# A change to a kernel

A Trainium2 kernel in Tile for eight cores. Each change is traced through the code before it is run; then its result is given, and at the end why.

## The inputs

From the reference program:

~~~python
kernel_name = 'mk_macaron_d2_jaxref_r8_199578'
~~~

The reference program's inputs, by name, type and shape, before any split over the cores:

~~~text
L0_attn_x: bfloat16 [8, 512, 128]
L0_attn_Wq: bfloat16 [128, 128]
L0_attn_Wk: bfloat16 [128, 128]
L0_attn_Wv: bfloat16 [128, 128]
L0_attn_Wo: bfloat16 [128, 128]
L0_attn_gamma: bfloat16 [128]
L0_attn_beta: bfloat16 [128]
L0_ffn_U1: bfloat16 [128, 32]
L0_ffn_V1: bfloat16 [32, 512]
L0_ffn_b1: bfloat16 [512]
L0_ffn_U2: bfloat16 [512, 32]
L0_ffn_V2: bfloat16 [32, 128]
L0_ffn_b2: bfloat16 [128]
L1_attn_Wq: bfloat16 [256, 128]
L1_attn_Wk: bfloat16 [256, 128]
L1_attn_Wv: bfloat16 [1024, 128]
L1_attn_Wo: bfloat16 [128, 1024]
L1_ffn_router_w: bfloat16 [8, 128]
L1_ffn_router_bias: bfloat16 [8]
L1_ffn_sw1: bfloat16 [128, 256]
L1_ffn_sw3: bfloat16 [128, 256]
L1_ffn_sw2: bfloat16 [256, 128]
L1_ffn_ew1: bfloat16 [8, 128, 128]
L1_ffn_ew2: bfloat16 [8, 128, 128]
~~~

## The kernel

This version passes the check below. Parts that the changes do not touch are left out, as marked.

~~~python
import numpy as np
import ml_dtypes
import concourse.bass as bass
from concourse import mybir
BF = mybir.dt.bfloat16
F32 = mybir.dt.float32
AF = mybir.ActivationFunctionType
OP = mybir.AluOpType
AX = mybir.AxisListType
P = 128
def input_shard_spec():
    return {"L0_attn_x": (("core_a", "core_b", "hbm"), None, None)}
TAIL = {"V": 125.0, "A": 155.0, "T": 190.0, "G": 130.0, "D": 1900.0}
def dve(n, psum=False, mode=1, ptr=0):
    return ((62 if psum else 66) + n / mode) / 0.96 + 60 * ptr
def act(n, psum=True, ptr=0):
    return n / 1.2 + (51 if psum else 93) + 93 * ptr
def pe(*ns):
    return sum(max(27.0, n / 1.95) for n in ns)
class PS:
    def __init__(self, tag, shape, dt):
        self.tag, self.shape, self.dt, self.t = tag, shape, dt, None
    def __getitem__(self, k):
        return self.t[k]
def base(k):
    if isinstance(k, PS):
        return k
    if isinstance(k, tuple):
        for z in k:
            b = base(z)
            if b is not None:
                return b
    return None
class Op:
    __slots__ = ("eng", "dur", "fn", "r", "w", "preds", "succs", "n", "prio", "end", "ndep", "tab", "bias")
class Sched:
    def __init__(self, slots, alloc):
        self.ops = []
        self.keep = []
        self.lastw, self.readers = {}, {}
        self.slots = slots
        self.alloc = alloc
        self.free = {e: 0.0 for e in TAIL}
        self.done = {}
        self.tab = None
        self.slot_free = {t: [0.0] * n for t, n in slots.items()}
        self.ps_left = {}
    def key(self, k):
        if isinstance(k, (PS, str, int)):
            return k
        if isinstance(k, tuple):
            return tuple(self.key(z) for z in k)
        self.keep.append(k)
        return ("id", id(k))
    def op(self, eng, dur, fn, r=(), w=(), tab=None, bias=0.0):
        o = Op()
        o.eng, o.dur, o.fn, o.tab, o.bias = eng, dur, fn, tab, bias
        o.r, o.w = [self.key(k) for k in r], [self.key(k) for k in w]
        o.preds, o.succs, o.n, o.end = set(), [], len(self.ops), None
        for k in o.r:
            if k in self.lastw:
                o.preds.add(self.lastw[k])
        for k in o.w:
            if k in self.lastw:
                o.preds.add(self.lastw[k])
            for q in self.readers.get(k, ()):
                o.preds.add(q)
        o.preds.discard(o)
        for k in o.r:
            self.readers.setdefault(k, []).append(o)
        for k in o.w:
            self.lastw[k] = o
            self.readers[k] = []
        for k in {base(z) for z in o.r + o.w} - {None}:
            self.ps_left[k] = self.ps_left.get(k, 0) + 1
        self.ops.append(o)
        return o
    @staticmethod
    def _tail(p, e):
        if p.eng == e == "T":
            return 0.0
        return TAIL["V" if p.eng == "VA" else p.eng]
    def run(self):
        ops = [o for o in self.ops if o.end is None]
        for o in ops:
            o.succs = []
        for o in ops:
            for p in o.preds:
                if p.end is None:
                    p.succs.append(o)
        for o in reversed(ops):
            o.prio = o.dur if not isinstance(o.dur, dict) else min(o.dur.values())
            o.prio += max((s.prio + self._tail(o, s.eng) for s in o.succs), default=0.0)
        for o in ops:
            o.ndep = sum(1 for p in o.preds if p.end is None)
        ready = [o for o in ops if o.ndep == 0]
        left = len(ops)
        while left:
            best = None
            cands = []
            for o in ready:
                engs = o.dur if isinstance(o.dur, dict) else {o.eng: o.dur}
                for e, d in engs.items():
                    t = 0.0
                    for p in o.preds:
                        t = max(t, p.end + self._tail(p, e))
                    k = next((b for b in map(base, o.w) if b is not None and b.t is None), None)
                    if k is not None:
                        fr = self.slot_free[k.tag]
                        if not fr:
                            continue
                        t = max(t, min(fr))
                    d2 = d
                    if e == "A" and o.tab is not None and self.tab is not None and self.tab not in o.tab:
                        t = max(t, self.free[e] + 1283)
                    s = max(t, self.free[e])
                    cands.append((s, o, e, d2))
            if not cands:
                raise RuntimeError("scheduler is stuck")
            smin = min(c[0] for c in cands)
            win = [c for c in cands if c[0] <= smin + 40]
            s, o, e, d = max(win, key=lambda c: (c[1].prio + c[1].bias - (200 if c[2] != "V" and isinstance(c[1].dur, dict) else 0), -c[1].n))
            for k in map(base, o.w):
                if k is not None and k.t is None:
                    fr = self.slot_free[k.tag]
                    fr.remove(min(fr))
                    k.t = self.alloc(k)
            if o.tab is not None and e == "A":
                if self.tab is None or self.tab not in o.tab:
                    self.tab = o.tab[0]
            o.fn(e) if isinstance(o.dur, dict) else o.fn()
            o.eng = e
            o.end = s + d
            self.free[e] = o.end
            for k in {base(z) for z in o.r + o.w} - {None}:
                self.ps_left[k] -= 1
                if self.ps_left[k] == 0:
                    self.slot_free[k.tag].append(o.end + TAIL[e])
            ready.remove(o)
            left -= 1
            for q in o.succs:
                q.ndep -= 1
                if q.ndep == 0:
                    ready.append(q)
def kernel(tc, ins, outs):
    from contextlib import ExitStack
    with ExitStack() as st:
        _body(tc, ins, outs, st)
def _body(tc, ins, outs, st):
    nc = tc.nc
    out = outs[0]
    cst = st.enter_context(tc.sbuf_pool(name="cst", bufs=1))
    slots = {"big": 2, "s": 4, "pt": 8, "qx": 5, "hh": 3, "hg": 3, "y": 3, "yT": 3, "fh": 4, "fsq": 2, "fu": 2, "ft": 2}
    pools = {t: st.enter_context((tc.psum_pool if t in ("big", "s") else tc.sbuf_pool)(name="p" + t, bufs=n)) for t, n in slots.items()}
    cnt = [0]
    def alloc(k):
        cnt[0] += 1
        return pools[k.tag].tile(k.shape, k.dt, name=f"{k.tag}{cnt[0]}", tag=k.tag)
    S = Sched(slots, alloc)
    op = S.op
    def sb(shape, dt=BF, name="t"):
        cnt[0] += 1
        return cst.tile(shape, dt, name=f"{name}_{cnt[0]}")
    mm = nc.tensor.matmul
    V, A, G = nc.vector, nc.scalar, nc.gpsimd
    def dma(dst, src, ns=100.0):
        op("D", ns, lambda: nc.sync.dma_start(out=dst[:] if not isinstance(dst, bass.AP) else dst, in_=src), w=[dst])
    def const_bf(arr, name, ns):
        t = nc.inline_tensor(np.ascontiguousarray(arr.astype(ml_dtypes.bfloat16)), name=name)
        s = sb(list(arr.shape), BF, name)
        dma(s, t[:], ns)
        return s
    def load(name, shape, ap, ns=100.0):
        t = sb(shape, BF, "w_" + name)
        dma(t, ap, ns)
        return t
    def memset(t, ap, val, ns=150.0, key=None):
        op("G", ns, lambda: G.memset(ap, val), w=[key if key is not None else t])
    x0 = []
    for i in range(4):
        x0.append(load(f"x{i}", [P, P], ins["L0_attn_x"][0, i * P:(i + 1) * P, :], 180))
    ident_np = np.eye(P, dtype=np.float32)
    triu_np = np.triu(np.ones((P, P), np.float32))
    hm0 = np.zeros((P, 16, P), np.float32)
    hm1 = np.zeros((P, 8, P), np.float32)
    for p in range(P):
        hm0[p, p // 8, :] = 1.0
        hm1[p, p // 16, :] = 1.0
    ident_t = const_bf(ident_np, "cid", 180)
    ident = ident_t[:]
    U1 = load("U1", [P, 32], ins["L0_ffn_U1"][:, :])
# ... lines 192 to 208 left out
    memset(gb, gb[:], 0.0, 240)
    op("D", 60, lambda: nc.sync.dma_start(out=gb[0:1, 0, :], in_=ins["L0_attn_gamma"].rearrange("(o d) -> o d", o=1)), w=[gb])
    op("D", 60, lambda: nc.sync.dma_start(out=gb[0:1, 1, :], in_=ins["L0_attn_beta"].rearrange("(o d) -> o d", o=1)), w=[gb])
    hm0s = const_bf(hm0, "hm0", 1450)
    rw = load("rw", [8, P], ins["L1_ffn_router_w"][:, :])
    rb = load("rb", [P, 8], ins["L1_ffn_router_bias"].rearrange("(o d) -> o d", o=1).broadcast_to([P, 8]))
    sw1 = load("sw1", [P, 256], ins["L1_ffn_sw1"][:, :], 180)
# ... lines 216 to 220 left out
    W1k = load("W1k", [P, 2, P], ins["L1_attn_Wk"].rearrange("(c p) d -> p c d", p=P), 360)
    W1v = load("W1v", [P, 8, P], ins["L1_attn_Wv"].rearrange("(c p) d -> p c d", p=P), 1450)
    W1o = load("W1o", [P, 8, P], ins["L1_attn_Wo"].rearrange("d (c p) -> d c p", p=P), 800)
    hm1s = const_bf(hm1, "hm1", 720)
    triu16_t = const_bf(16.0 * triu_np, "ctr", 180)
    triu16 = triu16_t[:]
    def tr(dst_ps, src):
        nc.tensor.transpose(dst_ps, src, ident[: src.shape[0], : src.shape[0]])
    def copy(dst, dkey, src, skey, n, psum=True, mode=1, bias=0.0):
        def f(e):
            d = dst() if callable(dst) else dst
            if e == "V":
                V.tensor_copy(d, src())
            else:
                A.copy(d, src())
        op("VA", {"V": dve(n, psum, mode), "A": act(n, psum)}, f, r=[skey], w=[dkey], bias=bias)
    ln_n = [0]
    def layernorm(x, xkey, dst, dkey):
        k = ln_n[0]
        ln_n[0] += 1
        mv, rs = sb([P, 2], F32, "mv"), sb([P, 1], F32, "rs")
        op("V", dve(P), lambda: V.bn_stats(bst[:, k, 0:6], x), r=[xkey, "bst"], w=[("bst", k)])
        op("V", 80, lambda: V.bn_aggr(mv[:], bst[:, k, :]), r=[("bst", k)], w=[mv])
        op("G", 505, lambda: G.tensor_tensor(rs[:], mv[:, 1:2], nhalf[:], op=OP.pow), r=[mv, nhalf], w=[rs])
        op("V", dve(P, ptr=1) - 10, lambda: V.tensor_scalar(dst, x, mv[:, 0:1], rs[:], op0=OP.subtract, op1=OP.mult),
           r=[xkey, mv, rs], w=[dkey])
    def ln_T(x, xkey):
        xn = sb([P, P], BF, "xn")
        layernorm(x, xkey, xn[:], xn)
        ps = PS("s", [P, P], BF)
        op("T", pe(P), lambda: tr(ps[:], xn[:]), r=[xn, ident_t], w=[ps])
        xT = sb([P, P], BF, "xT")
        copy(xT[:], xT, lambda: ps[:], ps, P, True, 2)
        return xT
# ... lines 255 to 263 left out
    def f_u2():
        for c in range(4):
            tr(pu2[:, c, :], U2[:, c, :])
# ... lines 267 to 275 left out
    op("V", dve(512, True), lambda: V.tensor_scalar(FW2[:], pw2[:], 0.5, None, op0=OP.mult), r=[pw2], w=[FW2])
    FW2h = sb([P, 4, P])
    op("G", 900, lambda: G.tensor_scalar(FW2h[:], FW2[:], 0.5, None, op0=OP.mult), r=[FW2], w=[FW2h])
    b2h = sb([P, P])
    op("G", 492, lambda: G.tensor_scalar(b2h[:], b2r[:], 0.5, None, op0=OP.mult), r=[b2r], w=[b2h])
    GT, GE, EX = "gelu_tanh", "gelu", "exp"
    fence = {}
    def ffn0_tile(x, xkey, native, tab_fence_out):
        xT = ln_T(x, xkey)
        ps = PS("s", [P, 4, P], F32)
        def f1():
            for c in range(4):
                mm(ps[:, c, :], FW1[:, c * P:(c + 1) * P], xT[:], start=True, stop=False)
                mm(ps[:, c, :], b1r[:, c * P:(c + 1) * P], onesb[:], start=False, stop=True)
        op("T", pe(*[P] * 8), f1, r=[xT, FW1, b1r, onesb], w=[ps])
        h = PS("fh", [P, 4, P], BF)
        if native:
            op("A", act(512), lambda: A.activation(h[:], ps[:], AF.Gelu_apprx_tanh), r=[ps], w=[h] + tab_fence_out, tab=(GT,))
        else:
            sq, u, t = PS("fsq", [P, 512], BF), PS("fu", [P, 512], F32), PS("ft", [P, 512], BF)
            flat = lambda: ps[:].rearrange("p a b -> p (a b)")
            op("A", act(512), lambda: A.activation(sq[:], flat(), AF.Square), r=[ps], w=[sq])
            op("V", dve(512), lambda: V.scalar_tensor_tensor(u[:], sq[:], 1.0 / 0.044715, flat(), op0=OP.add, op1=OP.mult), r=[sq, ps], w=[u])
            op("A", act(512, False), lambda: A.activation(t[:], u[:], AF.Tanh, scale=0.044715 * float(np.sqrt(2.0 / np.pi))),
               r=[u], w=[t], tab=(EX, GE, GT))
            op("V", dve(512), lambda: V.scalar_tensor_tensor(h[:].rearrange("p a b -> p (a b)"), t[:], 1.0, flat(), op0=OP.add, op1=OP.mult),
               r=[t, ps], w=[h])
        fw2 = FW2 if native else FW2h
        po = PS("s", [P, P], F32)
        def f2():
            for c in range(4):
                mm(po[:], h[:, c, :], fw2[:, c, :], start=(c == 0), stop=False)
            mm(po[:], onesb[:], b2h[:], start=False, stop=True)
        op("T", pe(*[P] * 5), f2, r=[h, fw2, b2h, onesb], w=[po])
        xo = sb([P, P], F32, "x")
        op("V", dve(P), lambda: V.tensor_tensor(xo[:], po[:], x, op=OP.add), r=[po, xkey], w=[xo])
        return xo
    x1 = [ffn0_tile(x0[i][:], x0[i], True, [("g0", i)]) for i in range(4)]
    w4 = sb([P, 4, P])
    pw = PS("s", [P, 4, P], BF)
    def f_w4():
        for c, w in enumerate(qkvo):
            tr(pw[:, c, :], w[:])
# ... lines 319 to 328 left out
    op("G", 400, lambda: G.tensor_copy(betb[:], gT[:, 1:2].broadcast_to([P, P])), r=[gT], w=[betb])
    WoG = sb([P, P])
    op("G", 574, lambda: G.tensor_scalar(WoG[:], w4[:, 3, :], gT[:, 0:1], None, op0=OP.mult), r=[w4, gT], w=[WoG])
# ... lines 332 to 334 left out
    copy(bWo[:], bWo, lambda: psb[:], psb, P)
    va = [sb([P, 16, 9], BF, "va0") for _ in range(4)]
    kT = [sb([P, P], BF, "kT") for _ in range(4)]
    qx = [PS("qx", [P, 16, P], BF) for _ in range(4)]
    xb = [sb([P, P], F32, "xb") for _ in range(4)]
    for i in range(4):
        memset(va[i], va[i][:, :, 8:9], 1.0, 60, key=(va[i], 1))
    mx = sb([P, 32], BF, "mx")
    def qkv0(i):
        xT = ln_T(x1[i][:], x1[i])
        pq = PS("s", [P, 3, P], F32)
        def f():
            mm(pq[:, 0, :], w4[:, 0, :], xT[:], start=True, stop=True)
            mm(pq[:, 1, :], w4[:, 1, :], xT[:], start=True, stop=True)
            mm(pq[:, 2, :], xT[:], w4[:, 2, :], start=True, stop=True)
        op("T", pe(P, P, P), f, r=[xT, w4], w=[pq])
        sq = sb([P, 2, P], BF, "sq")
        op("A", act(256), lambda: A.activation(sq[:], pq[:, 0:2, :], AF.Square), r=[pq], w=[sq])
        pn = PS("s", [P, 32], F32)
        def fn():
            for c in range(2):
                mm(pn[:, 16 * c:16 * c + 16], sq[:, c, :], hm0s[:, :, 0], start=True, stop=True)
        op("T", pe(16, 16), fn, r=[sq, hm0s], w=[pn])
        if i == 0:
            op("V", dve(32), lambda: V.tensor_copy(mx[:], pn[:]), r=[pn], w=["mx"])
        else:
            op("V", dve(32), lambda: V.tensor_tensor(mx[:], mx[:], pn[:], op=OP.max), r=[pn, "mx"], w=["mx"])
        q = sb([P, P], BF, "q")
        copy(q[:], q, lambda: pq[:, 0, :], pq, P)
        copy(kT[i][:], kT[i], lambda: pq[:, 1, :], pq, P)
        op("V", dve(2048, mode=2), lambda: V.tensor_tensor(qx[i][:], q[:, None, :].broadcast_to([P, 16, P]), hm0s[:], op=OP.mult),
           r=[q, hm0s], w=[qx[i]])
        copy(va[i][:, :, 0:8], (va[i], 0), lambda: pq[:, 2, :].rearrange("p (d h) -> p h d", h=16), pq, P)
        op("G", 409, lambda: G.tensor_tensor(xb[i][:], x1[i][:], bWo[:], op=OP.add), r=[x1[i], bWo], w=[xb[i]])
# ... lines 369 to 371 left out
    SAFE = 60.0
    mx2, mprod = sb([16, 2], F32, "mx2"), sb([16, 1], BF, "mprod")
    bnd, safe = sb([1, 1], F32, "bnd"), sb([1, 1], mybir.dt.int32, "safe")
# ... lines 375 to 379 left out
    op("V", dve(256), lambda: V.tensor_reduce(mx2[:], pt1[:], axis=AX.X, op=OP.max), r=[pt1], w=[mx2])
    op("V", 75, lambda: V.tensor_tensor(mprod[:], mx2[:, 0:1], mx2[:, 1:2], op=OP.mult), r=[mx2], w=[mprod])
    op("T", 200, lambda: tr(pt2[:], mprod[:]), r=[mprod, ident_t], w=[pt2])
    op("V", 90, lambda: V.tensor_reduce(bnd[:], pt2[:], axis=AX.X, op=OP.max), r=[pt2], w=[bnd])
    op("V", 75, lambda: V.tensor_scalar(safe[:], bnd[:], (SAFE / sc) ** 2, None, op0=OP.is_le), r=[bnd], w=[safe])
    osb = [sb([P, 16, 8], F32, "o") for i in range(4)]
    x2 = [sb([P, P], F32, "x") for i in range(4)]
    def attn0(i):
        o = osb[i]
        av = PS("s", [P, 16, 9], F32)
        for g in range(4):
            pT = PS("pt", [P, 4, 512], BF)
            for j0 in range(0, i + 1, 2):
                m = min(2, i + 1 - j0)
                sps = PS("big", [P, 2, 512], F32)
                def f(sps=sps, m=m, j0=j0, g=g):
                    for jj in range(m):
                        mm(sps[:, jj, :], kT[j0 + jj][:], qx[i][:, 4 * g:4 * g + 4, :].rearrange("p r t -> p (r t)"),
                           start=True, stop=True)
                op("T", pe(*[512] * m), f, r=[kT[j0 + jj] for jj in range(m)] + [qx[i]], w=[sps])
                op("A", act(512 * m), lambda pT=pT, sps=sps, j0=j0, m=m: A.activation(pT[:, j0:j0 + m, :], sps[:, :m, :], AF.Exp, scale=sc),
                   r=[sps] + [("g0", k) for k in range(4)], w=[(pT, j0)] + ([("pd", pT)] if j0 + m == i + 1 else []) + [("ex", i, g, j0)],
                   tab=(EX,))
            dg = lambda pT=pT: pT[:, i, :].rearrange("p (r t) -> p r t", r=4)
            op("G", 579, lambda dg=dg: G.affine_select(dg(), dg(), pattern=[[0, 4], [1, P]], compare_op=OP.is_ge, fill=0.0,
                                                       base=0, channel_multiplier=-1), w=[("pd", pT)])
            def fa(pT=pT, g=g):
                for r in range(4):
                    h = 4 * g + r
                    for j in range(i + 1):
                        mm(av[:, h, :], pT[:, j, r * P:(r + 1) * P], va[j][:, h, :], start=(j == 0), stop=(j == i))
            op("T", 28 * 4 * (i + 1), fa,
               r=[(pT, j0) for j0 in range(0, i + 1, 2)] + [("pd", pT)] + [(va[j], z) for j in range(i + 1) for z in (0, 1)], w=[av])
        rec = sb([P, 16, 1], F32, "rec")
        op("V", 165, lambda: V.reciprocal(rec[:], av[:, :, 8:9]), r=[av], w=[rec])
        op("V", dve(P), lambda: V.tensor_tensor(o[:], av[:, :, 0:8], rec[:].broadcast_to([P, 16, 8]), op=OP.mult), r=[av, rec], w=[o])
    NEAR = 2
    xkeep, fb = [], {}
    def true_max_attention():
        f = lambda shape, dt, n: cst.tile(shape, dt, name="fb_" + n)
        scr, pb, pTs = f([P, 512], F32, "scr"), f([P, 512], BF, "pb"), f([P, 4, P], BF, "pT")
        m1, r1 = f([P, 1], F32, "m1"), f([P, 1], F32, "r1")
        of, xn = [f([P, 16, 8], F32, f"o{i}") for i in range(4)], f([P, P], BF, "xn")
        st6, mv, rs = f([P, 9], F32, "st"), f([P, 2], F32, "mv"), f([P, 1], F32, "rs")
        xT = f([P, P], BF, "xT")
        pst = lambda tag, shape, dt: alloc(PS(tag, shape, dt))
        G.memset(st6[:, 6:8], 0.0)
        G.memset(st6[:, 8:9], 128e-5)
        with tc.For_i(0, 16) as hd:
            for i in range(4):
                n = (i + 1) * P
                ps = pst("s", [P, 512], F32)
                for j in range(i + 1):
                    mm(ps[:, j * P:(j + 1) * P], qx[i][:, bass.ds(hd, 1), :].rearrange("p o t -> p (o t)"), kT[j][:], start=True, stop=True)
                V.tensor_copy(scr[:, :n], ps[:, :n])
                G.affine_select(scr[:, n - P:n], scr[:, n - P:n], pattern=[[-1, P]], compare_op=OP.is_ge, fill=-3.0e38,
                                base=0, channel_multiplier=1)
                V.tensor_reduce(m1[:], scr[:, :n], axis=AX.X, op=OP.max)
                V.tensor_scalar(scr[:, :n], scr[:, :n], m1[:], None, op0=OP.subtract)
                A.activation(pb[:, :n], scr[:, :n], AF.Exp, scale=sc)
                pt = pst("s", [P, 4, P], BF)
                for j in range(i + 1):
                    tr(pt[:, j, :], pb[:, j * P:(j + 1) * P])
                V.tensor_copy(pTs[:, :i + 1, :], pt[:, :i + 1, :])
                pa = pst("s", [P, 9], F32)
                for j in range(i + 1):
                    mm(pa[:], pTs[:, j, :], va[j][:, bass.ds(hd, 1), :].rearrange("p o d -> p (o d)"), start=(j == 0), stop=(j == i))
                V.reciprocal(r1[:], pa[:, 8:9])
                V.tensor_scalar(of[i][:, bass.ds(hd, 1), :].rearrange("p o d -> p (o d)"), pa[:, 0:8], r1[:], None, op0=OP.mult)
        for i in range(4):
            ov = of[i][:].rearrange("p h d -> p (h d)")
            V.bn_stats(st6[:, 0:6], ov)
            V.bn_aggr(mv[:], st6[:])
            G.tensor_tensor(rs[:], mv[:, 1:2], nhalf[:], op=OP.pow)
            V.tensor_scalar(xn[:], ov, mv[:, 0:1], rs[:], op0=OP.subtract, op1=OP.mult)
            pt = pst("s", [P, P], BF)
            tr(pt[:], xn[:])
            V.tensor_copy(xT[:], pt[:])
            yp = pst("s", [P, P], F32)
            mm(yp[:], xT[:], WoG[:], start=True, stop=True)
            V.tensor_tensor(xb[i][:], yp[:], xb[i][:], op=OP.add)
        G.memset(WoG[:], 0.0)
        for i in range(4):
            if i < NEAR:
                G.memset(osb[i][:], 0.0)
            else:
                G.memset(qx[i][:], 0.0)
    def post0(i):
        o = osb[i]
        oT = ln_T(o[:].rearrange("p h d -> p (h d)"), o)
        yp = PS("s", [P, P], F32)
        op("T", pe(P), lambda: mm(yp[:], oT[:], WoG[:], start=True, stop=True), r=[oT, WoG], w=[yp])
        xo = x2[i]
        op("V", dve(P), lambda: V.tensor_tensor(xo[:], yp[:], xb[i][:], op=OP.add), r=[yp, xb[i]], w=[xo])
    for i in range(NEAR):
        attn0(i)
    with tc.manual_schedule():
        S.run()
    flag = nc.values_load(safe[:], min_val=0, max_val=1, skip_runtime_bounds_check_because="is_le yields 0 or 1")
    with tc.If(flag == 0, preferred_fallthrough_block=False):
        true_max_attention()
    for i in range(NEAR, 4):
        attn0(i)
    for i in range(4):
        post0(i)
    exps = [("ex", i, g, j0) for i in range(4) for g in range(4) for j0 in range(0, i + 1, 2)]
    x3 = [ffn0_tile(x2[i][:], x2[i], False, []) for i in range(4)]
    def wT(src, n, name):
        dst = sb([P, n, P], BF, name)
        keys = []
        for a in range(0, n, 4):
            m = min(4, n - a)
            ps = PS("s", [P, 4, P], BF)
            def f(ps=ps, a=a, m=m):
                for c in range(m):
                    tr(ps[:, c, :], src[:, a + c, :])
            op("T", pe(*[P] * m), f, r=[src, ident_t], w=[ps])
            copy(dst[:, a:a + m, :], (dst, a), lambda ps=ps, m=m: ps[:, :m, :], ps, P * m, True, 2)
            keys.append((dst, a))
        return dst, keys
# ... lines 500 to 504 left out
    op("G", 200, lambda: G.tensor_scalar(rb2[:], rb[:], 2.0, None, op0=OP.mult), r=[rb], w=[rb2])
# ... lines 506 to 510 left out
        xT = ln_T(x, xkey)
# ... lines 512 to 514 left out
        def f():
            for k in range(2):
                mm(pa[:, k * P:(k + 1) * P], sw1[:, k * P:(k + 1) * P], xT[:], start=True, stop=True)
            for k in range(2):
                mm(pa[:, (2 + k) * P:(3 + k) * P], sw3[:, k * P:(k + 1) * P], xT[:], start=True, stop=True)
# ... lines 520 to 523 left out
        op("V", 70, lambda: V.tensor_scalar(s2[:], th8[:], 1.0, None, op0=OP.add), r=[th8], w=[s2])
        op("V", 75, lambda: V.scalar_tensor_tensor(sel2[:], th8[:], 1.0, rb2[:], op0=OP.add, op1=OP.add), r=[th8, rb2], w=[sel2])
        op("V", 77, lambda: V.max(m8[:], sel2[:]), r=[sel2], w=[m8])
        sm, den = sb([P, 8], F32), sb([P, 1], F32)
        op("V", 200, lambda: V.scalar_tensor_tensor(sm[:], sel2[:], m8[:, 1:2], s2[:], op0=OP.is_ge, op1=OP.mult, accum_out=den[:]),
           r=[sel2, m8, s2], w=[sm, den])
        d2, hf, rr, gm = sb([P, 1], F32), sb([P, 1], F32), sb([P, 1], F32), sb([P, 8], F32)
        op("V", 70, lambda: V.tensor_scalar(d2[:], den[:], 2e-9, None, op0=OP.add), r=[den], w=[d2])
        op("V", 70, lambda: V.tensor_scalar(hf[:], den[:], 2e-9, 0.5, op0=OP.is_le, op1=OP.mult), r=[den], w=[hf])
        op("V", 75, lambda: V.reciprocal(rr[:], d2[:]), r=[d2], w=[rr])
        op("V", 195, lambda: V.tensor_scalar(gm[:], sel2[:], m8[:, 1:2], hf[:], op0=OP.is_ge, op1=OP.mult), r=[sel2, m8, hf], w=[gm])
        g = sb([P, 8], BF, "g")
        op("V", 140, lambda: V.scalar_tensor_tensor(g[:], sm[:], rr[:], gm[:], op0=OP.mult, op1=OP.max), r=[sm, rr, gm], w=[g])
# ... lines 537 to 539 left out
        op("V", dve(256), lambda: V.scalar_tensor_tensor(si[:], th[:], 1.0, pa[:, 0:2 * P], op0=OP.add, op1=OP.mult), r=[th, pa], w=[si])
        op("V", dve(256), lambda: V.scalar_tensor_tensor(sh[:].rearrange("p a b -> p (a b)"), si[:], 0.5, pa[:, 2 * P:4 * P], op0=OP.mult, op1=OP.mult),
           r=[si, pa], w=[sh])
# ... lines 543 to 548 left out
        hh, hg = PS("hh", [P, 8, P], BF), PS("hg", [P, 8, P], BF)
# ... lines 550 to 554 left out
        op("V", dve(1024), lambda: V.tensor_tensor(hg[:], pg[:], hh[:], op=OP.mult), r=[pg, hh], w=[hg])
# ... lines 556 to 562 left out
        op("V", dve(P), lambda: V.scalar_tensor_tensor(xo, po[:], 0.5, x, op0=OP.mult, op1=OP.add), r=[po, xkey], w=[xokey])
    x4 = []
    for i in range(4):
        xo = sb([P, P], F32, "x")
        moe_tile(x3[i][:], x3[i], xo[:], xo, exps)
        x4.append(xo)
    qx1 = [PS("qx", [P, 16, P], BF) for _ in range(4)]
    kT1 = [sb([P, 2, P], BF, "kT1") for _ in range(4)]
    va1 = [sb([P, 16, 65], BF, "va1") for _ in range(4)]
    for i in range(4):
        memset(va1[i], va1[i][:, :, 64:65], 1.0, 60, key=(va1[i], 2))
    def qkv1(i):
        xT = ln_T(x4[i][:], x4[i])
        pq = PS("s", [P, 4, P], F32)
        def f():
            for c in range(2):
                mm(pq[:, c, :], W1qT[:, c, :], xT[:], start=True, stop=True)
                mm(pq[:, 2 + c, :], W1kT[:, c, :], xT[:], start=True, stop=True)
        op("T", pe(*[P] * 4), f, r=[xT] + kq + kk, w=[pq])
        q = sb([P, 2, P], BF, "q1")
        copy(q[:], q, lambda: pq[:, 0:2, :], pq, 256)
        copy(kT1[i][:], kT1[i], lambda: pq[:, 2:4, :], pq, 256)
        for c in range(2):
            op("V", dve(1024, mode=2),
               lambda c=c: V.tensor_tensor(qx1[i][:, 8 * c:8 * c + 8, :], q[:, c, None, :].broadcast_to([P, 8, P]), hm1s[:], op=OP.mult),
               r=[q, hm1s], w=[(qx1[i], c)])
        for c in range(2):
            vps = PS("s", [P, 512], F32)
            op("T", pe(512), lambda c=c, vps=vps: mm(vps[:], xT[:], W1vT[:, 4 * c:4 * c + 4, :].rearrange("p a b -> p (a b)"),
                                                     start=True, stop=True), r=[xT] + kv, w=[vps])
            copy(va1[i][:, 8 * c:8 * c + 8, 0:64], (va1[i], c), lambda vps=vps: vps[:].rearrange("p (h e) -> p h e", e=64), vps, 512)
    for i in range(4):
        qkv1(i)
    x5 = []
    def attn1(i):
        y = PS("y", [P, 16, 64], BF)
        for g in range(4):
            c = g // 2
            pT = PS("pt", [P, 4, 512], BF)
            for j0 in range(0, i + 1, 2):
                m = min(2, i + 1 - j0)
                sps = PS("big", [P, 2, 512], F32)
                def f(sps=sps, m=m, j0=j0, g=g, c=c):
                    for jj in range(m):
                        mm(sps[:, jj, :], kT1[j0 + jj][:, c, :],
                           qx1[i][:, 4 * g:4 * g + 4, :].rearrange("p r t -> p (r t)"), start=True, stop=True)
                op("T", pe(*[512] * m), f, r=[kT1[j0 + jj] for jj in range(m)] + [(qx1[i], c)], w=[sps])
                op("A", act(512 * m), lambda pT=pT, sps=sps, j0=j0, m=m: A.activation(pT[:, j0:j0 + m, :], sps[:, :m, :], AF.Square, bias=4.0),
                   r=[sps], w=[(pT, j0)] + ([("pd", pT)] if j0 + m == i + 1 else []))
            dg = lambda pT=pT: pT[:, i, :].rearrange("p (r t) -> p r t", r=4)
# ... lines 613 to 629 left out
            op("V", 69, lambda av=av, rec=rec: V.tensor_scalar(rec[:], av[:, :, 64:65], 32e-12, None, op0=OP.add), r=[av], w=[rec])
            op("V", 94, lambda rec=rec, rec2=rec2: V.reciprocal(rec2[:], rec[:]), r=[rec], w=[rec2])
            op("V", dve(256), lambda av=av, rec2=rec2, g=g: V.tensor_tensor(
                y[:, 4 * g:4 * g + 4, :], av[:, :, 0:64], rec2[:].broadcast_to([P, 4, 64]), op=OP.mult), r=[av, rec2], w=[(y, g)])
        yf = lambda: y[:].rearrange("p h e -> p (h e)")
        yT = PS("yT", [P, 8, P], BF)
# ... lines 636 to 648 left out
        op("V", dve(P), lambda: V.tensor_tensor(xo[:], yp[:], x4[i][:], op=OP.add), r=[yp, x4[i]], w=[xo])
# ... lines 650 to 653 left out
    every = [sb([P, 8, P], BF, "every") for i in range(4)]
    with tc.collective(replica_groups=[list(range(8))], shared_outs=[e[:] for e in every], sems=4) as cc:
        for i in range(4):
            moe_tile(x5[i][:], x5[i], mine[i][:], mine[i], [])
            op("G", 100, lambda i=i: cc.remote_dma_broadcast_einops(every[i][:], mine[i][:], remote_sem=cc.sems[i], repeat="R p f -> S p R f"),
               r=[mine[i]], w=[("sent", i)])
        with tc.manual_schedule():
            S.run()
        for i in range(4):
            cc.wait_inc(cc.sems[i], 16, acquire=[every[i][:]])
            nc.sync.dma_start(out=out[:, i * P:(i + 1) * P, :].rearrange("r p d -> p r d"), in_=every[i][:])
~~~

## The check

Each version is built for the chip and then run in the instruction-level simulator with its race detector on. The run must end, and the outputs must be finite and agree with the reference within bounds. A version can fail by a data race, a semaphore race, a deadlock, NaN or inf, wrong values, a read of memory that it has not written, or a refusal by the build. The simulator fills memory that was never written with NaN and refuses most reads of bytes that still belong to an earlier tile. Tile gives a tile its slot at its first write; tiles of one tag take their slots in the order in which the code first writes them, while other ready work may be reordered; a deadlock over slots is found when the kernel is built. The race detector takes semaphore waits and drains, with what follows from them, as order. Queue order serves between TensorE's matmuls and transposes, except in the row-tile case below; on another engine it does not order a compute instruction's write after an earlier compute instruction's read, whatever the distance. It also counts as data races, when nothing orders them, two engines on one PSUM bank and 32-partition quadrant, reads included; two matmuls from different row tiles of one tiling mode into one bank and quadrant; and two Pool instructions in which different Q7 cores both read or both write the same 16 partitions, the cores being counted from each operand's start partition. A wait on an engine's compute instruction covers its earlier compute instructions. Most reads of SBUF or PSUM bytes last written under another tensor's name are refused, padding included.

## Change 1, to the kernel above

~~~diff
--- before.py
+++ after.py
@@ -32,7 +32,9 @@
                 return b
     return None
 class Op:
-    __slots__ = ("eng", "dur", "fn", "r", "w", "preds", "succs", "n", "prio", "end", "ndep", "tab", "bias")
+    __slots__ = ("engs", "fn", "r", "w", "preds", "succs", "n", "prio", "end", "ndep", "tab", "phase", "ctx", "out",
+                 "names", "bases", "wb", "first", "eng", "start")
+BIAS = {}
 class Sched:
     def __init__(self, slots, alloc):
         self.ops = []
@@ -40,11 +42,8 @@
         self.lastw, self.readers = {}, {}
         self.slots = slots
         self.alloc = alloc
-        self.free = {e: 0.0 for e in TAIL}
-        self.done = {}
-        self.tab = None
-        self.slot_free = {t: [0.0] * n for t, n in slots.items()}
-        self.ps_left = {}
+        self.phase = 0
+        self.ctx = None
     def key(self, k):
         if isinstance(k, (PS, str, int)):
             return k
@@ -52,11 +51,13 @@
             return tuple(self.key(z) for z in k)
         self.keep.append(k)
         return ("id", id(k))
-    def op(self, eng, dur, fn, r=(), w=(), tab=None, bias=0.0):
+    def op(self, eng, dur, fn, r=(), w=(), tab=None):
         o = Op()
-        o.eng, o.dur, o.fn, o.tab, o.bias = eng, dur, fn, tab, bias
+        o.engs = list(dur.items()) if isinstance(dur, dict) else [(eng, dur)]
+        o.fn, o.tab, o.phase, o.ctx = fn, tab, self.phase, self.ctx
+        o.out = isinstance(dur, dict)
         o.r, o.w = [self.key(k) for k in r], [self.key(k) for k in w]
-        o.preds, o.succs, o.n, o.end = set(), [], len(self.ops), None
+        o.preds, o.succs, o.n = set(), [], len(self.ops)
         for k in o.r:
             if k in self.lastw:
                 o.preds.add(self.lastw[k])
@@ -71,77 +72,104 @@
         for k in o.w:
             self.lastw[k] = o
             self.readers[k] = []
-        for k in {base(z) for z in o.r + o.w} - {None}:
-            self.ps_left[k] = self.ps_left.get(k, 0) + 1
+        o.bases = {base(z) for z in o.r + o.w} - {None}
         self.ops.append(o)
         return o
-    @staticmethod
-    def _tail(p, e):
-        if p.eng == e == "T":
-            return 0.0
-        return TAIL["V" if p.eng == "VA" else p.eng]
-    def run(self):
-        ops = [o for o in self.ops if o.end is None]
-        for o in ops:
+    def prepare(self):
+        for o in self.ops:
+            o.wb = {base(z) for z in o.w} - {None}
+        for o in self.ops:
             o.succs = []
-        for o in ops:
+        for o in self.ops:
             for p in o.preds:
-                if p.end is None:
-                    p.succs.append(o)
-        for o in reversed(ops):
-            o.prio = o.dur if not isinstance(o.dur, dict) else min(o.dur.values())
-            o.prio += max((s.prio + self._tail(o, s.eng) for s in o.succs), default=0.0)
-        for o in ops:
-            o.ndep = sum(1 for p in o.preds if p.end is None)
-        ready = [o for o in ops if o.ndep == 0]
-        left = len(ops)
-        while left:
-            best = None
-            cands = []
-            for o in ready:
-                engs = o.dur if isinstance(o.dur, dict) else {o.eng: o.dur}
-                for e, d in engs.items():
-                    t = 0.0
-                    for p in o.preds:
-                        t = max(t, p.end + self._tail(p, e))
-                    k = next((b for b in map(base, o.w) if b is not None and b.t is None), None)
-                    if k is not None:
-                        fr = self.slot_free[k.tag]
+                p.succs.append(o)
+        for o in reversed(self.ops):
+            o.prio = min(d for e, d in o.engs)
+            o.prio += max((s.prio + (0.0 if o.engs[0][0] == s.engs[0][0] == "T" else TAIL[o.engs[0][0]]) for s in o.succs), default=0.0)
+    def plan(self, bias=None):
+        bias = BIAS if bias is None else bias
+        free = {e: 0.0 for e in TAIL}
+        tab = None
+        slot_free = {t: [0.0] * n for t, n in self.slots.items()}
+        left = {}
+        for o in self.ops:
+            o.end = None
+            o.ndep = len(o.preds)
+            for b in o.bases:
+                left[b] = left.get(b, 0) + 1
+        pr = {o: o.prio + bias.get(o.ctx, 0.0) for o in self.ops}
+        order, placed = [], set()
+        for phase in range(1 + max(o.phase for o in self.ops)):
+            ready = [[o, None] for o in self.ops if o.phase == phase and o.ndep == 0]
+            todo = sum(1 for o in self.ops if o.phase == phase)
+            if phase:
+                for e in "VATG":
+                    free[e] += 450.0
+            while todo:
+                cands = []
+                smin = 1e18
+                for it in ready:
+                    o = it[0]
+                    if it[1] is None:
+                        it[1] = {}
+                        for e, d in o.engs:
+                            t = 0.0
+                            for p in o.preds:
+                                x = p.end + (0.0 if p.eng == e == "T" else TAIL[p.eng])
+                                if x > t:
+                                    t = x
+                            it[1][e] = t
+                    sl = 0.0
+                    if o.wb and not o.wb <= placed:
+                        k = next(k for k in o.wb if k not in placed)
+                        fr = slot_free[k.tag]
                         if not fr:
                             continue
-                        t = max(t, min(fr))
-                    d2 = d
-                    if e == "A" and o.tab is not None and self.tab is not None and self.tab not in o.tab:
-                        t = max(t, self.free[e] + 1283)
-                    s = max(t, self.free[e])
-                    cands.append((s, o, e, d2))
-            if not cands:
-                raise RuntimeError("scheduler is stuck")
-            smin = min(c[0] for c in cands)
-            win = [c for c in cands if c[0] <= smin + 40]
-            s, o, e, d = max(win, key=lambda c: (c[1].prio + c[1].bias - (200 if c[2] != "V" and isinstance(c[1].dur, dict) else 0), -c[1].n))
-            for k in map(base, o.w):
-                if k is not None and k.t is None:
-                    fr = self.slot_free[k.tag]
+                        sl = min(fr)
+                    for e, d in o.engs:
+                        t = max(it[1][e], sl, free[e])
+                        if e == "A" and o.tab is not None and tab not in o.tab:
+                            t = max(t, free[e] + 1283)
+                        if t < smin:
+                            smin = t
+                        cands.append((t, o, e, d, it))
+                if not cands:
+                    raise RuntimeError("scheduler is stuck")
+                best = None
+                for c in cands:
+                    if c[0] <= smin + 40:
+                        v = pr[c[1]] - (200 if c[1].out and c[2] != c[1].engs[0][0] else 0)
+                        if best is None or v > best[0]:
+                            best = (v, c)
+                s, o, e, d, it = best[1]
+                o.first = [k for k in o.wb if k not in placed]
+                placed.update(o.first)
+                for k in o.first:
+                    fr = slot_free[k.tag]
                     fr.remove(min(fr))
-                    k.t = self.alloc(k)
-            if o.tab is not None and e == "A":
-                if self.tab is None or self.tab not in o.tab:
-                    self.tab = o.tab[0]
-            o.fn(e) if isinstance(o.dur, dict) else o.fn()
-            o.eng = e
-            o.end = s + d
-            self.free[e] = o.end
-            for k in {base(z) for z in o.r + o.w} - {None}:
-                self.ps_left[k] -= 1
-                if self.ps_left[k] == 0:
-                    self.slot_free[k.tag].append(o.end + TAIL[e])
-            ready.remove(o)
-            left -= 1
-            for q in o.succs:
-                q.ndep -= 1
-                if q.ndep == 0:
-                    ready.append(q)
+                if o.tab is not None and e == "A" and tab not in o.tab:
+                    tab = o.tab[0]
+                o.eng, o.start, o.end = e, s, s + d
+                free[e] = o.end
+                for k in o.bases:
+                    left[k] -= 1
+                    if left[k] == 0:
+                        slot_free[k.tag].append(o.end + TAIL[e])
+                order.append(o)
+                ready.remove(it)
+                todo -= 1
+                for q in o.succs:
+                    q.ndep -= 1
+                    if q.ndep == 0 and q.phase == phase:
+                        ready.append([q, None])
+        return order, max(o.end for o in self.ops)
+    def emit(self, order, phase):
+        for o in order:
+            if o.phase != phase:
+                continue
+            for k in o.first:
+                k.t = self.alloc(k)
+            o.names = o.fn(o.eng) if o.out else o.fn()
 def kernel(tc, ins, outs):
     from contextlib import ExitStack
     with ExitStack() as st:
@@ -150,7 +178,7 @@
     nc = tc.nc
     out = outs[0]
     cst = st.enter_context(tc.sbuf_pool(name="cst", bufs=1))
-    slots = {"big": 2, "s": 4, "pt": 8, "qx": 5, "hh": 3, "hg": 3, "y": 3, "yT": 3, "fh": 4, "fsq": 2, "fu": 2, "ft": 2}
+    slots = {"big": 2, "s": 4, "pt": 8, "hh": 3, "hg": 3, "y": 3, "yT": 3, "fh": 4, "fsq": 2, "fu": 2, "ft": 2}
     pools = {t: st.enter_context((tc.psum_pool if t in ("big", "s") else tc.sbuf_pool)(name="p" + t, bufs=n)) for t, n in slots.items()}
     cnt = [0]
     def alloc(k):
@@ -181,11 +209,13 @@
         x0.append(load(f"x{i}", [P, P], ins["L0_attn_x"][0, i * P:(i + 1) * P, :], 180))
     ident_np = np.eye(P, dtype=np.float32)
     triu_np = np.triu(np.ones((P, P), np.float32))
-    hm0 = np.zeros((P, 16, P), np.float32)
-    hm1 = np.zeros((P, 8, P), np.float32)
+    hm0 = np.zeros((P, 4, P), np.float32)
+    hm1 = np.zeros((P, 2, P), np.float32)
+    hs = np.zeros((P, 16), np.float32)
     for p in range(P):
-        hm0[p, p // 8, :] = 1.0
-        hm1[p, p // 16, :] = 1.0
+        hm0[p, p // 8 % 4, :] = 1.0
+        hm1[p, p // 16 % 2, :] = 1.0
+        hs[p, p // 8] = 1.0
     ident_t = const_bf(ident_np, "cid", 180)
     ident = ident_t[:]
     U1 = load("U1", [P, 32], ins["L0_ffn_U1"][:, :])
@@ -209,7 +239,8 @@
     memset(gb, gb[:], 0.0, 240)
     op("D", 60, lambda: nc.sync.dma_start(out=gb[0:1, 0, :], in_=ins["L0_attn_gamma"].rearrange("(o d) -> o d", o=1)), w=[gb])
     op("D", 60, lambda: nc.sync.dma_start(out=gb[0:1, 1, :], in_=ins["L0_attn_beta"].rearrange("(o d) -> o d", o=1)), w=[gb])
-    hm0s = const_bf(hm0, "hm0", 1450)
+    hm0s = const_bf(hm0, "hm0", 360)
+    hss = const_bf(hs, "hs", 100)
     rw = load("rw", [8, P], ins["L1_ffn_router_w"][:, :])
     rb = load("rb", [P, 8], ins["L1_ffn_router_bias"].rearrange("(o d) -> o d", o=1).broadcast_to([P, 8]))
     sw1 = load("sw1", [P, 256], ins["L1_ffn_sw1"][:, :], 180)
@@ -221,19 +252,16 @@
     W1k = load("W1k", [P, 2, P], ins["L1_attn_Wk"].rearrange("(c p) d -> p c d", p=P), 360)
     W1v = load("W1v", [P, 8, P], ins["L1_attn_Wv"].rearrange("(c p) d -> p c d", p=P), 1450)
     W1o = load("W1o", [P, 8, P], ins["L1_attn_Wo"].rearrange("d (c p) -> d c p", p=P), 800)
-    hm1s = const_bf(hm1, "hm1", 720)
+    hm1s = const_bf(hm1, "hm1", 180)
     triu16_t = const_bf(16.0 * triu_np, "ctr", 180)
     triu16 = triu16_t[:]
     def tr(dst_ps, src):
         nc.tensor.transpose(dst_ps, src, ident[: src.shape[0], : src.shape[0]])
-    def copy(dst, dkey, src, skey, n, psum=True, mode=1, bias=0.0):
+    def copy(dst, dkey, src, skey, n, psum=True, mode=1):
         def f(e):
             d = dst() if callable(dst) else dst
-            if e == "V":
-                V.tensor_copy(d, src())
-            else:
-                A.copy(d, src())
-        op("VA", {"V": dve(n, psum, mode), "A": act(n, psum)}, f, r=[skey], w=[dkey], bias=bias)
+            return V.tensor_copy(d, src()) if e == "V" else A.copy(d, src())
+        op("VA", {"V": dve(n, psum, mode), "A": act(n, psum)}, f, r=[skey], w=[dkey])
     ln_n = [0]
     def layernorm(x, xkey, dst, dkey):
         k = ln_n[0]
@@ -242,7 +270,8 @@
         op("V", dve(P), lambda: V.bn_stats(bst[:, k, 0:6], x), r=[xkey, "bst"], w=[("bst", k)])
         op("V", 80, lambda: V.bn_aggr(mv[:], bst[:, k, :]), r=[("bst", k)], w=[mv])
         op("G", 505, lambda: G.tensor_tensor(rs[:], mv[:, 1:2], nhalf[:], op=OP.pow), r=[mv, nhalf], w=[rs])
-        op("V", dve(P, ptr=1) - 10, lambda: V.tensor_scalar(dst, x, mv[:, 0:1], rs[:], op0=OP.subtract, op1=OP.mult),
+        op("VG", {"V": dve(P, ptr=1) - 10, "G": 574},
+           lambda e: (V if e == "V" else G).tensor_scalar(dst, x, mv[:, 0:1], rs[:], op0=OP.subtract, op1=OP.mult),
            r=[xkey, mv, rs], w=[dkey])
     def ln_T(x, xkey):
         xn = sb([P, P], BF, "xn")
@@ -310,7 +339,11 @@
         xo = sb([P, P], F32, "x")
         op("V", dve(P), lambda: V.tensor_tensor(xo[:], po[:], x, op=OP.add), r=[po, xkey], w=[xo])
         return xo
-    x1 = [ffn0_tile(x0[i][:], x0[i], True, [("g0", i)]) for i in range(4)]
+    x1 = []
+    for i in range(4):
+        S.ctx = ("ffn0", i)
+        x1.append(ffn0_tile(x0[i][:], x0[i], True, [("g0", i)]))
+    S.ctx = "w0"
     w4 = sb([P, 4, P])
     pw = PS("s", [P, 4, P], BF)
     def f_w4():
@@ -335,12 +368,14 @@
     copy(bWo[:], bWo, lambda: psb[:], psb, P)
     va = [sb([P, 16, 9], BF, "va0") for _ in range(4)]
     kT = [sb([P, P], BF, "kT") for _ in range(4)]
-    qx = [PS("qx", [P, 16, P], BF) for _ in range(4)]
+    qx = [sb([P, 4, P], BF, "qx") for _ in range(4)]
     xb = [sb([P, P], F32, "xb") for _ in range(4)]
     for i in range(4):
         memset(va[i], va[i][:, :, 8:9], 1.0, 60, key=(va[i], 1))
     mx = sb([P, 32], BF, "mx")
+    q0 = []
     def qkv0(i):
+        S.ctx = ("qkv0", i)
         xT = ln_T(x1[i][:], x1[i])
         pq = PS("s", [P, 3, P], F32)
         def f():
@@ -353,16 +388,17 @@
         pn = PS("s", [P, 32], F32)
         def fn():
             for c in range(2):
-                mm(pn[:, 16 * c:16 * c + 16], sq[:, c, :], hm0s[:, :, 0], start=True, stop=True)
-        op("T", pe(16, 16), fn, r=[sq, hm0s], w=[pn])
+                mm(pn[:, 16 * c:16 * c + 16], sq[:, c, :], hss[:], start=True, stop=True)
+        op("T", pe(16, 16), fn, r=[sq, hss], w=[pn])
         if i == 0:
             op("V", dve(32), lambda: V.tensor_copy(mx[:], pn[:]), r=[pn], w=["mx"])
         else:
             op("V", dve(32), lambda: V.tensor_tensor(mx[:], mx[:], pn[:], op=OP.max), r=[pn, "mx"], w=["mx"])
         q = sb([P, P], BF, "q")
+        q0.append(q)
         copy(q[:], q, lambda: pq[:, 0, :], pq, P)
         copy(kT[i][:], kT[i], lambda: pq[:, 1, :], pq, P)
-        op("V", dve(2048, mode=2), lambda: V.tensor_tensor(qx[i][:], q[:, None, :].broadcast_to([P, 16, P]), hm0s[:], op=OP.mult),
+        op("V", dve(512, mode=2), lambda: V.tensor_tensor(qx[i][:], q[:, None, :].broadcast_to([P, 4, P]), hm0s[:], op=OP.mult),
            r=[q, hm0s], w=[qx[i]])
         copy(va[i][:, :, 0:8], (va[i], 0), lambda: pq[:, 2, :].rearrange("p (d h) -> p h d", h=16), pq, P)
         op("G", 409, lambda: G.tensor_tensor(xb[i][:], x1[i][:], bWo[:], op=OP.add), r=[x1[i], bWo], w=[xb[i]])
@@ -385,6 +421,7 @@
     osb = [sb([P, 16, 8], F32, "o") for i in range(4)]
     x2 = [sb([P, P], F32, "x") for i in range(4)]
     def attn0(i):
+        S.ctx = ("attn0", i)
         o = osb[i]
         av = PS("s", [P, 16, 9], F32)
         for g in range(4):
@@ -394,7 +431,8 @@
                 sps = PS("big", [P, 2, 512], F32)
                 def f(sps=sps, m=m, j0=j0, g=g):
                     for jj in range(m):
-                        mm(sps[:, jj, :], kT[j0 + jj][:], qx[i][:, 4 * g:4 * g + 4, :].rearrange("p r t -> p (r t)"),
+                        rows = slice(32 * g, 32 * g + 32)
+                        mm(sps[:, jj, :], kT[j0 + jj][rows, :], qx[i][rows, :, :].rearrange("p r t -> p (r t)"),
                            start=True, stop=True)
                 op("T", pe(*[512] * m), f, r=[kT[j0 + jj] for jj in range(m)] + [qx[i]], w=[sps])
                 op("A", act(512 * m), lambda pT=pT, sps=sps, j0=j0, m=m: A.activation(pT[:, j0:j0 + m, :], sps[:, :m, :], AF.Exp, scale=sc),
@@ -421,7 +459,7 @@
         m1, r1 = f([P, 1], F32, "m1"), f([P, 1], F32, "r1")
         of, xn = [f([P, 16, 8], F32, f"o{i}") for i in range(4)], f([P, P], BF, "xn")
         st6, mv, rs = f([P, 9], F32, "st"), f([P, 2], F32, "mv"), f([P, 1], F32, "rs")
-        xT = f([P, P], BF, "xT")
+        xT, qh = f([P, P], BF, "xT"), f([P, P], BF, "qh")
         pst = lambda tag, shape, dt: alloc(PS(tag, shape, dt))
         G.memset(st6[:, 6:8], 0.0)
         G.memset(st6[:, 8:9], 128e-5)
@@ -429,8 +467,9 @@
             for i in range(4):
                 n = (i + 1) * P
                 ps = pst("s", [P, 512], F32)
+                G.tensor_tensor(qh[:], q0[i][:], hss[:, bass.ds(hd, 1)].broadcast_to([P, P]), op=OP.mult)
                 for j in range(i + 1):
-                    mm(ps[:, j * P:(j + 1) * P], qx[i][:, bass.ds(hd, 1), :].rearrange("p o t -> p (o t)"), kT[j][:], start=True, stop=True)
+                    mm(ps[:, j * P:(j + 1) * P], qh[:], kT[j][:], start=True, stop=True)
                 V.tensor_copy(scr[:, :n], ps[:, :n])
                 G.affine_select(scr[:, n - P:n], scr[:, n - P:n], pattern=[[-1, P]], compare_op=OP.is_ge, fill=-3.0e38,
                                 base=0, channel_multiplier=1)
@@ -465,6 +504,7 @@
             else:
                 G.memset(qx[i][:], 0.0)
     def post0(i):
+        S.ctx = ("post0", i)
         o = osb[i]
         oT = ln_T(o[:].rearrange("p h d -> p (h d)"), o)
         yp = PS("s", [P, P], F32)
@@ -473,17 +513,22 @@
         op("V", dve(P), lambda: V.tensor_tensor(xo[:], yp[:], xb[i][:], op=OP.add), r=[yp, xb[i]], w=[xo])
     for i in range(NEAR):
         attn0(i)
-    with tc.manual_schedule():
-        S.run()
-    flag = nc.values_load(safe[:], min_val=0, max_val=1, skip_runtime_bounds_check_because="is_le yields 0 or 1")
-    with tc.If(flag == 0, preferred_fallthrough_block=False):
-        true_max_attention()
+    S.phase = 1
+    S.ctx = None
+    def branch():
+        flag = nc.values_load(safe[:], min_val=0, max_val=1, skip_runtime_bounds_check_because="is_le yields 0 or 1")
+        with tc.If(flag == 0, preferred_fallthrough_block=False):
+            true_max_attention()
     for i in range(NEAR, 4):
         attn0(i)
     for i in range(4):
         post0(i)
     exps = [("ex", i, g, j0) for i in range(4) for g in range(4) for j0 in range(0, i + 1, 2)]
-    x3 = [ffn0_tile(x2[i][:], x2[i], False, []) for i in range(4)]
+    x3 = []
+    for i in range(4):
+        S.ctx = ("ffn1", i)
+        x3.append(ffn0_tile(x2[i][:], x2[i], False, []))
+    S.ctx = "w1"
     def wT(src, n, name):
         dst = sb([P, n, P], BF, name)
         keys = []
@@ -563,15 +608,17 @@
         op("V", dve(P), lambda: V.scalar_tensor_tensor(xo, po[:], 0.5, x, op0=OP.mult, op1=OP.add), r=[po, xkey], w=[xokey])
     x4 = []
     for i in range(4):
+        S.ctx = ("moe0", i)
         xo = sb([P, P], F32, "x")
         moe_tile(x3[i][:], x3[i], xo[:], xo, exps)
         x4.append(xo)
-    qx1 = [PS("qx", [P, 16, P], BF) for _ in range(4)]
+    qx1 = [sb([P, 2, 2, P], BF, "qx1") for _ in range(4)]
     kT1 = [sb([P, 2, P], BF, "kT1") for _ in range(4)]
     va1 = [sb([P, 16, 65], BF, "va1") for _ in range(4)]
     for i in range(4):
         memset(va1[i], va1[i][:, :, 64:65], 1.0, 60, key=(va1[i], 2))
     def qkv1(i):
+        S.ctx = ("qkv1", i)
         xT = ln_T(x4[i][:], x4[i])
         pq = PS("s", [P, 4, P], F32)
         def f():
@@ -582,10 +629,9 @@
         q = sb([P, 2, P], BF, "q1")
         copy(q[:], q, lambda: pq[:, 0:2, :], pq, 256)
         copy(kT1[i][:], kT1[i], lambda: pq[:, 2:4, :], pq, 256)
-        for c in range(2):
-            op("V", dve(1024, mode=2),
-               lambda c=c: V.tensor_tensor(qx1[i][:, 8 * c:8 * c + 8, :], q[:, c, None, :].broadcast_to([P, 8, P]), hm1s[:], op=OP.mult),
-               r=[q, hm1s], w=[(qx1[i], c)])
+        op("V", dve(512, mode=2) + 30,
+           lambda: V.tensor_tensor(qx1[i][:], q[:, :, None, :].broadcast_to([P, 2, 2, P]),
+                                   hm1s[:, None, :, :].broadcast_to([P, 2, 2, P]), op=OP.mult), r=[q, hm1s], w=[qx1[i]])
         for c in range(2):
             vps = PS("s", [P, 512], F32)
             op("T", pe(512), lambda c=c, vps=vps: mm(vps[:], xT[:], W1vT[:, 4 * c:4 * c + 4, :].rearrange("p a b -> p (a b)"),
@@ -595,6 +641,7 @@
         qkv1(i)
     x5 = []
     def attn1(i):
+        S.ctx = ("attn1", i)
         y = PS("y", [P, 16, 64], BF)
         for g in range(4):
             c = g // 2
@@ -604,9 +651,12 @@
                 sps = PS("big", [P, 2, 512], F32)
                 def f(sps=sps, m=m, j0=j0, g=g, c=c):
                     for jj in range(m):
-                        mm(sps[:, jj, :], kT1[j0 + jj][:, c, :],
-                           qx1[i][:, 4 * g:4 * g + 4, :].rearrange("p r t -> p (r t)"), start=True, stop=True)
-                op("T", pe(*[512] * m), f, r=[kT1[j0 + jj] for jj in range(m)] + [(qx1[i], c)], w=[sps])
+                        for z in range(2):
+                            a = 2 * (g % 2) + z
+                            rows = slice(32 * a, 32 * a + 32)
+                            mm(sps[:, jj, 256 * z:256 * z + 256], kT1[j0 + jj][rows, c, :],
+                               qx1[i][rows, c, :, :].rearrange("p r t -> p (r t)"), start=True, stop=True)
+                op("T", pe(*[512] * m), f, r=[kT1[j0 + jj] for jj in range(m)] + [qx1[i]], w=[sps])
                 op("A", act(512 * m), lambda pT=pT, sps=sps, j0=j0, m=m: A.activation(pT[:, j0:j0 + m, :], sps[:, :m, :], AF.Square, bias=4.0),
                    r=[sps], w=[(pT, j0)] + ([("pd", pT)] if j0 + m == i + 1 else []))
             dg = lambda pT=pT: pT[:, i, :].rearrange("p (r t) -> p r t", r=4)
@@ -654,11 +704,17 @@
     every = [sb([P, 8, P], BF, "every") for i in range(4)]
     with tc.collective(replica_groups=[list(range(8))], shared_outs=[e[:] for e in every], sems=4) as cc:
         for i in range(4):
+            S.ctx = ("moe1", i)
             moe_tile(x5[i][:], x5[i], mine[i][:], mine[i], [])
             op("G", 100, lambda i=i: cc.remote_dma_broadcast_einops(every[i][:], mine[i][:], remote_sem=cc.sems[i], repeat="R p f -> S p R f"),
                r=[mine[i]], w=[("sent", i)])
+        S.prepare()
+        order, _ = S.plan()
         with tc.manual_schedule():
-            S.run()
+            S.emit(order, 0)
+        branch()
+        with tc.manual_schedule():
+            S.emit(order, 1)
         for i in range(4):
             cc.wait_inc(cc.sems[i], 16, acquire=[every[i][:]])
             nc.sync.dma_start(out=out[:, i * P:(i + 1) * P, :].rearrange("r p d -> p r d"), in_=every[i][:])
~~~

### Trace

1. Hunks in order.
 - `Op`/`Sched`: `run` becomes `prepare`, `plan` and `emit`, with phases 0 and 1.
 - `slots` loses "qx".
 - `hm0` becomes [128,4,128], `hm1` [128,2,128], and `hs` [128,16] is new, loaded into `hss`.
 - `copy` returns its instruction and loses `bias`. `layernorm`'s last op may go to V or G.
 - `S.ctx` labels are added.
 - `qx` becomes four const tiles [128,4,128]; `q0` keeps the q tiles; the `pn` matmuls use `hss`.
 - `attn0` scores use 32 rows per g.
 - The fallback builds `qh` on GpSimd.
 - `branch()` wraps the If and moves inside the collective.
 - `qx1` becomes [128,2,2,128] with a single multiply.
 - `attn1` scores become two 32-row matmuls per bank, on `big` tiles.
 - The tail emits phase 0, the branch, then phase 1.

2. Scheduler. Does every op get emitted with its tiles allocated? `o.first = [k for k in o.wb if k not in placed]` records first writes, and `emit` walks the same order and runs `k.t = self.alloc(k)` before `o.fn`. Phase 1 starts from ops with `o.ndep == 0`, and successors enter only when `q.phase == phase`. A phase-0 op cannot depend on a later op, since preds come from earlier registrations. A slot returns to `slot_free` only when `left[k]` is 0, so planned first writes follow the last use of an earlier tile. On the first trip `tab` is None and `None not in o.tab` is true, which only adds 1283 to an estimate. No cycle appears here.

3. `layernorm`. On G, `tensor_scalar(dst, x, mv[:, 0:1], rs[:])` must not touch PSUM. The printed callers give `x0`, `x1`, `osb` and `x`-type tiles, all from `cst`; `xn` is SBUF too. All operands start at partition 0, so each Q7 core handles its own 16 partitions. Legal.

4. Masks. `hm0[p, p // 8 % 4, :]`: partition 40 has head 5, which is slot 1 of group 1. Rows 32 to 63 of `qx`, slot 1, keep only partitions 40 to 47. That is head 4·1+1 = 5, the same h as `4 * g + r`. The last one, partition 127, gives head 15, slot 3, g = 3. `hs[p, p // 8]` equals the old `hm0s[:, :, 0]`. The values match the earlier full-K product, whose other rows were zero.

5. `attn0` scores. Rows for g = 0..3 start at 0, 32, 64, 96, which are legal row-tile starts for both operands, each K = 32. Within one f, `jj` = 0 and 1 write `sps[:, jj, :]`, each 512 fp32 = 2048 bytes = one bank, and both use the same row tile. Could g and g+1 meet in one bank from different row tiles? `big` has 2 slots. A new tile reuses a slot only after the old tile's release, and that depends on the Exp that read it, which itself waited for its matmuls. So the ScalarE wait orders the two row tiles. This closes.

6. Fallback. `qh[:]` is written by `G.tensor_tensor(qh[:], q0[i][:], hss[:, bass.ds(hd, 1)].broadcast_to([P, P]), ...)` before the matmul reads it; `q0[i]` and `hss` were filled in phase 0. `G.memset(qx[i][:], 0.0)` covers the new shape, so scores become 0 and Exp 1 for the later tiles, with `WoG` zero. The code is consistent. Whether an If inside `tc.collective` is accepted rests on builder behaviour about which the Trainium skill does not say.

7. `qx1`. `q[:, :, None, :]` broadcast to [128,2,2,128] times `hm1s` broadcast over c. For c = 0 there are 8 heads of 16 partitions; head 3 lies on partitions 48 to 63, has `p // 16 % 2` = 1, and its row tile is 1. In `attn1`, g = 0 gives a = 0 and 1, holding heads 0,1 and 2,3; g = 1 gives a = 2 and 3. The columns 256·z hold r = 2z and 2z+1, so the layout of `pT` is kept.

8. `attn1` scores, first trip: i = 0, g = 0, j0 = 0, m = 1, jj = 0.
 - z = 0: rows 0:32, output `sps[:, 0, 0:256]`.
 - z = 1: rows 32:64, output `sps[:, 0, 256:512]`.
 
 Both outputs span 128 partitions, hence all four quadrants, and bytes 0–1023 and 1024–2047 of the same 2 KiB bank. The row tiles are (0) and (32) of the same 32-row mode.

9. Is there an order between these two matmuls? They sit in one `f` with no instruction of another engine between them, and no read of the first. Tile gives two TensorE instructions queue order only. The Trainium skill's PSUM page states that different row tiles cannot access one PSUM bank at the same time, that software must keep them apart, and that such writes raise a collision or give silently wrong sums. Disjoint columns do not help, since a bank is one RAM per partition. In-order completion, as the tensor engine page puts it, still lets the two streams overlap a few ns apart. The check excludes queue order across row tiles. The suspicion stands.

10. Does it recur, or might some trip avoid it? Middle trip: i = 2, g = 1, jj = 1 uses a = 2 and 3, rows 64 and 96, one bank again. Last trip: i = 3, g = 3, j0 = 2, jj = 1 likewise. Every trip has the pair, whatever the plan. `start=True` on z = 1 clears only has_written bits, so the z = 0 data would stay; nothing accumulates, and in the simulator the values would be right apart from the race.

11. Rest. The SBUF footprint shrinks: five `qx` slots of 4 KiB per partition become four tiles of 1 KiB, and `qx1` is 1 KiB each. The left-out part of `attn1` after `dg` decides nothing here.

12. Weighing. The riskiest build question is the If inside the collective, with no printed rule against it. The certain fault is in `attn1`: two 32-row matmuls from different row tiles into one bank and quadrants with nothing between them, on every schedule. The forecast is a data race reported by the detector at the first `attn1` score pair.

Verdict before the run: it fails with a data race (chance of passing: 5 in 100).

### Result

The version failed with a data race.

~~~text
concourse.bass_interp.WorkerRaceCondition: Worker process crashed during simulation: 1 (exit code 1), 2 (exit code 1), 3 (exit code 1), 4 (exit code 1), 5 (exit code 1), 6 (exit code 1), 7 (exit code 1), 8 (exit code 1)
Worker 1 raised bass_rust.PsumBankConflict: PSUM bank conflict (core 0): PE WRITE(big578_1772) and the earlier PE WRITE(big578_1772) both use PSUM bank 0, partitions 0-31, and nothing orders them: the earlier instruction is PE instruction #1070 and engine PE is only synchronized with PE instructions through #1062. PSUM collision: two Tensor Engine matmuls from different row tiles (stationary operands at SBUF partitions 0 and 32, tiling mode 32x128) write the same PSUM bank quadrant (partitions 0-127 and 0-127) without ordering. The PE array runs different row tiles of one tiling mode concurren [cut]
Prior Instruction I-1773 :  PE Matmult wait:S[DVE_88]>=233 out=[dt.float32@big578_1772_set:[[1024, 128], [1, 256]]] in=[dt.bfloat16@qx1_243_372_set:[[512, 32], [1, 256]], dt.bfloat16@kT1_246_375_set:[[256, 32], [1, 128]]] start_tensor_calc=True stop_tensor_calc=True tile_size=(32, 128) tile_position=(0, 0) ldweights=False  layer=timed_kernel
Current Instruction I-1774 :  PE Matmult out=[dt.float32@big578_1772_set+256:[[1024, 128], [1, 256]]] in=[dt.bfloat16@qx1_243_372_set+16384:[[512, 32], [1, 256]], dt.bfloat16@kT1_246_375_set+8192:[[256, 32], [1, 128]]] start_tensor_calc=True stop_tensor_calc=True tile_size=(32, 128) tile_position=(32, 0) ldweights=False  layer=timed_kernel
Prior Instruction Traceback:
File "kernel.py", line 176, in kernel
_body(tc, ins, outs, st)
File "kernel.py", line 717, in _body
S.emit(order, 1)
File "kernel.py", line 172, in emit
o.names = o.fn(o.eng) if o.out else o.fn()
~~~

## Trying a fix

Step 9 found this fault: I-1773 and I-1774 are its z = 0 and z = 1 matmuls, at SBUF partitions 0 and 32, both into bank 0 of big578_1772. One repair is to keep one row tile per bank: z should choose the bank and jj the half.

~~~diff
--- before.py
+++ after.py
@@ -655,8 +655,10 @@
                             a = 2 * (g % 2) + z
                             rows = slice(32 * a, 32 * a + 32)
-                            mm(sps[:, jj, 256 * z:256 * z + 256], kT1[j0 + jj][rows, c, :],
+                            mm(sps[:, z, 256 * jj:256 * jj + 256], kT1[j0 + jj][rows, c, :],
                                qx1[i][rows, c, :, :].rearrange("p r t -> p (r t)"), start=True, stop=True)
                 op("T", pe(*[512] * m), f, r=[kT1[j0 + jj] for jj in range(m)] + [qx1[i]], w=[sps])
-                op("A", act(512 * m), lambda pT=pT, sps=sps, j0=j0, m=m: A.activation(pT[:, j0:j0 + m, :], sps[:, :m, :], AF.Square, bias=4.0),
+                op("A", act(512 * m), lambda pT=pT, sps=sps, j0=j0, m=m: A.activation(
+                    pT[:, j0:j0 + m, :].rearrange("p j (z c) -> p j z c", c=256),
+                    sps[:, :, :256 * m].rearrange("p z (j c) -> p j z c", c=256), AF.Square, bias=4.0),
                    r=[sps], w=[(pT, j0)] + ([("pd", pT)] if j0 + m == i + 1 else []))
             dg = lambda pT=pT: pT[:, i, :].rearrange("p (r t) -> p r t", r=4)
~~~

Bank z now receives only row tile 2 * (g % 2) + z; its two jj writes share that tile, and reuse of the slot waits for the Square. The permuted read restores pT's order, and for m = 1 both written halves are read. The new risk is the activation's three free dimensions; the first fault may also hide another in the tail. Both weigh less than the closed conflict. Chance of passing: 83 in 100.

The patched version passed the check.

The run confirms that the build takes the three free dimensions of the Square's operands and that no other fault hid behind the first; it was not made on a chip. The patch cures the fault: z and jj swap places, so each bank gets one row tile. All of the change stays, the 32-row scores included. With m = 1 a tile now uses two banks where it used one. No other printed place needs mending.

## Why change 1 failed

The rule that decides the case stands in the check and in the Trainium skill's PSUM page: matmuls from different row tiles of one tiling mode may not write one bank and quadrant unordered, and queue order does not serve. Before the change one matmul over all 128 rows filled each bank of `sps`, so no second row tile existed.

A chip would report it too: the skill measured error 1004 at four or more fp32 columns per matmul, and these have 256.

The trace in hindsight. Steps 8 and 9 decided it. The reported trip differs from that of step 8: `sb` numbers four `qx1` tiles and then four `kT1` tiles in sequence, so i = 0 with j = 0 would be four apart, while `qx1_243` and `kT1_246` are three apart, which gives j = i - 1. Step 5 is borne out: the patched version keeps the 32-row `attn0` scores, one row tile per bank between Exp reads, and passes. The figures of step 11 hold: a `qx1` tile takes 2·2·128·2 = 1024 bytes per partition, and an old `qx` slot took 16·128·2 = 4096. Step 6 left open whether an If inside `tc.collective` is accepted; the message comes from simulation, so the build took it, and the patched version keeps it. Step 11 set aside the left-out part of `attn1`, and the patch needed nothing there.

To carry over. When a full-height matmul is split into row slices at different start partitions, check that no two slices of one tiling mode write the same PSUM bank and quadrant without a wait or an explicit drain between them; disjoint columns and queue order do not help.
